# A change to a kernel

A Trainium2 kernel in raw Bass. Each change is traced through the code before it is run; then its result is given, and at the end why.

## The inputs

From the reference program:

~~~python
kernel_name = 'mk_adaln_ffn_d1_seqx_r8_f2ea4c'
~~~

The reference program's inputs, by name, type and shape:

~~~text
x: float32 [32, 32, 256]
itok_B_0_6: int32 [32]
L0_cond_W: float32 [256, 256]
L0_cond_A: float32 [8, 16, 256]
L0_cond_Bm: float32 [8, 256, 16]
L0_cond_scalings: float32 [8]
L0_ffn_w_gate: float32 [8, 256]
L0_ffn_w1: float32 [8, 704, 256]
L0_ffn_w2: float32 [8, 256, 704]
L0_ffn_w3: float32 [8, 704, 256]
~~~

## The kernel

This version passes the check below. Parts that the changes do not touch are left out, as marked.

~~~python
from contextlib import ExitStack
import concourse.bass as bass
from concourse import mybir
P = 128
TOKENS = 1024
DIM = 256
KC = DIM // P
HALF = 512
HALVES = TOKENS // HALF
BATCH, SEQ = 32, 32
ADAPTERS, RANK = 8, 16
EXPERTS = 8
HIDDEN = 704
FULL = HIDDEN // P
TAIL = HIDDEN - FULL * P
TILES = TOKENS // P
PAIRS = EXPERTS // 2
TOP = 2
IN_HALF = TILES // HALVES
ITEM_COLS = 2 * KC * P
TAILS_AT = FULL * ITEM_COLS
DOWN_AT = TAILS_AT + KC * 2 * TAIL
W_COLS = DOWN_AT + FULL * DIM
STACK_AT = W_COLS
HI_COLS = W_COLS + DIM
SLOT_COLS = HI_COLS + W_COLS
RING = 4
RING_SHIFT = 2
PIECES = [slice(0, 2 * ITEM_COLS), slice(2 * ITEM_COLS, DOWN_AT), slice(DOWN_AT, W_COLS)]
HI_PIECES = [PIECES[0], PIECES[1], slice(DOWN_AT, HI_COLS)]
RAW_LOADS = [16, 16, 48]
PK_A = 0
PK_W = PK_A + KC * P
PK_B = PK_W + KC * DIM
PK_G = PK_B + DIM
PK_S = PK_G + KC * EXPERTS
PK_COLS = PK_S + 1
SLOTS = (TOP * TOKENS + EXPERTS * (P - 1)) // P
STEPS = 3
ITEMS = SLOTS * STEPS
WIDTH = [4 * P, 4 * P, 3 * P]
UNITS = [2 * P, 2 * P, P + TAIL]
CHOICES = TOP * TILES
SELECTED = 1
GU_BANKS = 4
HBUFS = 3
WARM_UP = 11
DIRECT = 2
SENT = SLOTS - DIRECT
PER_WORD = 6
WORDS = (SLOTS + 1) // PER_WORD
BITS = 4
GATHERED = 3
EARLY_SENDS = 5
LATE_SLOTS = (1, GATHERED + 1)
FIRST_TILES = 4
LOADED = [(GATHERED + 1, 6), (6, 10), (10, 14), (14, SLOTS)]
SCATTERED = {4: (0, 2), 5: (2, 4), 6: (4, 5), 7: (5, 7)}
PACE = 42
SHARES_AT = ITEMS - 22
SHARE_PARTS = 6
SHARES_BEHIND = 12
STAGED = 1
STAGED_LOW = 3
Q_IN = 128.0
LUT_MIN = -128.0
EXP_POLY = [1.2659316303564871e-11, 9.735014572243017e-09, 6.169693278934574e-06,
            0.0031588352285325527, 1.2130615711212158, 310.5437927246094, 39749.59375]
KEY_OFFSET = 8.0 * (1 - LUT_MIN / 2)
ROUND_SIGNED = 1.5 * 2.0 ** 23
ROUND_POSITIVE = 2.0 ** 23
ALU = mybir.AluOpType
ACT = mybir.ActivationFunctionType
# ... lines 74 to 79 left out
AX_X = mybir.AxisListType.X
def moe_kernel(nc, x_dram, pack_dram, idx_dram, w_dram, wtail_dram, comb_dram, out_dram):
    c_dram = nc.dram_tensor("cond_rows", (TOKENS, DIM), F32, kind="Internal").ap()
    xs_dram = nc.dram_tensor("slot_rows", (SLOTS * P, DIM), F32, kind="Internal").ap()
    y_dram = nc.dram_tensor("expert_rows", (TOP * TOKENS + SLOTS * P, DIM), F32, kind="Internal").ap()
    share_dram = nc.dram_tensor("shares", (P * TOP * TILES, 1), F32, kind="Internal").ap()
    with ExitStack() as ctx:
        def sb(name, shape, dt=F32):
            return ctx.enter_context(nc.sbuf_tensor(name, shape, dt))
        def ps(name):
            return ctx.enter_context(nc.psum_tensor(name, [P, HALF], F32))
        def sem(name):
            return ctx.enter_context(nc.semaphore(name))
        zeros = sb("zeros", [P, P], F32R)
        ident = sb("ident", [P, P])
        before = sb("before", [P, P], F16)
# ... lines 96 to 134 left out
        weight = sb("weight", [P, CHOICES])
# ... lines 136 to 154 left out
        with ExitStack() as early:
            def sb_early(name, shape, dt=F32):
                return early.enter_context(nc.sbuf_tensor(name, shape, dt))
# ... lines 158 to 171 left out
        with ExitStack() as under:
            at_low = ((STAGED_LOW + RING_SHIFT) % RING) * SLOT_COLS + HI_COLS
            under.enter_context(nc.sbuf_tensor("under_raw_low", [P, at_low], F32))
            raw_low = under.enter_context(nc.sbuf_tensor("raw_low", [P, W_COLS], F32))
        w_all = sb("w_all", [P, RING * SLOT_COLS], F32R)
        y_back = rows[:, 0:TOP * TILES, :].rearrange("p (k t) d -> p k t d", k=TOP)
        picks = logits[:, :].rearrange("p (t r) -> p t r", r=P)
        x_back = raw[:, 0:KC * TOKENS].rearrange("p (c t) -> p c t", c=KC)
        out_sb = raw[:, KC * TOKENS:2 * KC * TOKENS].rearrange("p (c t) -> p c t", c=KC)
# ... lines 181 to 187 left out
        gu = [ps(f"gu{i}") for i in range(GU_BANKS)]
# ... lines 189 to 196 left out
        pool_step = sem("pool_step")
# ... lines 198 to 247 left out
        h_hi_ready = sem("h_hi_ready")
        h_lo_ready = sem("h_lo_ready")
        down_done = sem("down_done")
        y_out = sem("y_out")
        scattered = sem("scattered")
        x_back_in = sem("x_back_in")
        y_in = [sem(f"y_in{i}") for i in range(HALVES)]
        y1_scaled = sem("y1_scaled")
        mixed = sem("mixed")
        weight_ready = sem("weight_ready")
        rows_zeroed = sem("rows_zeroed")
        share_out = sem("share_out")
        share_at_ready = sem("share_at_ready")
        share_in = sem("share_in")
        places_ready = sem("places_ready")
        y_hi_ready = sem("y_hi_ready")
        joined = sem("joined")
        out_ready = sem("out_ready")
        out_stored = sem("out_stored")
        def tok_of(h):
            return slice(h * HALF, (h + 1) * HALF)
        def as_f32(ap):
            return ap.bitcast(F32)
        def ring_at(e):
            return ((e + RING_SHIFT) % RING) * SLOT_COLS
        def hi_part(e, cols):
            return w_all[:, ring_at(e) + cols.start:ring_at(e) + cols.stop]
        def lo_part(e, cols):
            return w_all[:, ring_at(e) + HI_COLS + cols.start:ring_at(e) + HI_COLS + cols.stop]
        def stack_part(e, part):
            return w_all[part, ring_at(e) + STACK_AT:ring_at(e) + STACK_AT + DIM]
        def from_raw(e):
            return stage if e == STAGED else raw_low if e == STAGED_LOW else raw
        def raw_tail(e, part=slice(0, P)):
            return raw_low_tail[part, :] if e == STAGED_LOW else from_raw(e)[part, W_COLS:HI_COLS]
        def landed_of(e):
            return stage_in if e == STAGED else raw_low_in if e == STAGED_LOW else raw_in
        def in_raw_before(e):
            return 0 if e == STAGED + 1 else STAGED_LOW - 1 if e == STAGED_LOW + 1 else e - 1
        def turn_of(e):
            return 0 if e in (STAGED, STAGED_LOW) else e - (e > STAGED) - (e > STAGED_LOW)
        def turned_at(s):
            return 2 if s + 1 in LATE_SLOTS else 1
        LOW_HALF = slice(0, TAIL)
        def step_of(i):
            return i // STEPS, i % STEPS
# ... lines 294 to 301 left out
        def _(sp):
            for kc in range(KC):
                sp.dma_start(x[:, kc, 0:HALF], x_dram[:, kc, 0:HALF]).then_inc(x_in[kc], 16)
            sp.dma_start(x[:, :, HALF:], x_dram[:, :, HALF:]).then_inc(x_in[2], 16)
            def raw_weights(e):
                landed = landed_of(e)
                for k, cols in enumerate(PIECES):
                    if turn_of(e) and k < 2:
                        sp.wait_ge(raw_free[k], turn_of(e))
                    elif turn_of(e):
                        sp.wait_ge(w_ready, in_raw_before(e) + 1)
                    if e == STAGED + 1 and k == 1:
                        sp.wait_ge(rows_in[1], 16)
                    sp.dma_start(from_raw(e)[:, cols], w_dram[e, :, cols]).then_inc(landed[k], 16)
                for half in range(2):
                    sp.dma_start(raw_tail(e, slice(half * TAIL, (half + 1) * TAIL)),
                                 wtail_dram[e // 2, (e % 2) * TAIL:(e % 2 + 1) * TAIL, :]).then_inc(landed[2], 16)
            raw_weights(0)
            sp.wait_ge(zeros_ready, 1)
            sp.dma_start(xs_dram[LOADED[0][0] * P:, :].rearrange("(p r) (h d) -> p (r h) d", p=P, h=KC),
                         as_f32(zeros[:, :]).unsqueeze(1).broadcast_to(
                             [P, (SLOTS - LOADED[0][0]) * KC, P])).then_inc(slots_zeroed, 16)
            raw_weights(1)
            raw_weights(2)
            sp.wait_ge(xt_done, 1)
            raw_weights(STAGED_LOW)
            def slot_rows(g):
                first, stop = LOADED[g]
                sp.dma_start(rows[:, first:stop, :],
                             xs_dram[first * P:stop * P, :].rearrange("(s p) d -> p s d", p=P)).then_inc(loaded[g], 16)
            for i in range(2):
                sp.wait_ge(c_sent[i], 16 * TOP * FIRST_TILES)
            slot_rows(0)
            sp.wait_ge(w_ready, STAGED + 1)
            for g in range(1, len(LOADED)):
                slot_rows(g)
            sp.dma_start(y_dram[0:TOP * TOKENS, :].rearrange("(p r) (h d) -> p (r h) d", p=P, h=KC),
                         as_f32(zeros[:, :]).unsqueeze(1).broadcast_to(
                             [P, TOP * TILES * KC, P])).then_inc(rows_zeroed, 16)
            for e in range(4, EXPERTS):
                raw_weights(e)
            sp.wait_ge(w_ready, EXPERTS)
            sp.dma_start(x_back, x_dram[:, :, :]).then_inc(x_back_in, 16)
            sp.wait_ge(scattered, 16 * SENT)
            back = y_dram[0:TOP * TOKENS, :].rearrange("(k h p t) d -> k h p t d", k=TOP, h=HALVES, p=P)
            for h in range(HALVES):
                for k in range(TOP):
                    sp.dma_start(y_back[:, k, h * IN_HALF:(h + 1) * IN_HALF, :], back[k, h]).then_inc(y_in[h], 16)
            for b in range(KC * HALVES):
                sp.wait_ge(out_ready, b + 1)
                h, c = b // KC, b % KC
                sp.dma_start(out_dram[:, c, tok_of(h)], out_sb[:, c, tok_of(h)]).then_inc(out_stored, 16)
            sp.wait_ge(out_stored, 16 * KC * HALVES)
        @block.gpsimd
        def _(pool):
# ... lines 357 to 389 left out
            def gather(s):
                nc.gpsimd.indirect_dma_start(
                    out=rows[:, s, :], out_offset=None, in_=c_dram[:, :],
                    in_offset=bass.IndirectOffsetOnAxis(ap=src_i[:, s:s + 1], axis=0)).then_inc(rows_in[s], 16)
            def low(e, k):
                cols = PIECES[k]
                return nc.gpsimd.tensor_tensor(lo_part(e, cols), from_raw(e)[:, cols], as_f32(hi_part(e, cols)),
                                               ALU.subtract)
            def tail_low(e):
                stack = stack_part(e, LOW_HALF)
                return nc.gpsimd.tensor_tensor(stack, raw_tail(e, LOW_HALF), as_f32(stack), ALU.subtract)
            def send(n):
                t, k = n // TOP, n % TOP
                j = k * TILES + t
                pool.wait_ge(c_out, t // 2 + 1)
                nc.gpsimd.indirect_dma_start(
                    out=xs_dram[:, :], out_offset=bass.IndirectOffsetOnAxis(ap=pos_i[:, j:j + 1], axis=0),
                    in_=c_rows[:, t, :], in_offset=None).then_inc(c_sent[t // FIRST_TILES], 16)
            pool.wait_ge(pos_ready, 1)
            pool.wait_ge(slots_zeroed, 16)
            for n in range(EARLY_SENDS):
                send(n)
            pool.wait_ge(src_ready, 1)
            pool.wait_ge(c_stored, 16 * (TILES // 2))
            for s in range(1, GATHERED + 1):
                gather(s)
            for n in range(EARLY_SENDS, CHOICES):
                send(n)
            def scatter(s):
                pool.wait_ge(dst_ready, 1)
                pool.wait_ge(rows_zeroed, 16)
                pool.wait_ge(y_out, s + 1)
                nc.gpsimd.indirect_dma_start(
                    out=y_dram[:, :], out_offset=bass.IndirectOffsetOnAxis(ap=dst_i[:, s:s + 1], axis=0),
                    in_=rows[:, s, :], in_offset=None).then_inc(scattered, 16)
            def beside_piece(e, k):
                if e in SCATTERED and SCATTERED[e][0] + k < SCATTERED[e][1]:
                    scatter(SCATTERED[e][0] + k)
            pool.wait_ge(w_ready, 2)
            for e in (2, 3):
                for k in range(len(PIECES)):
                    pool.wait_ge(whi_ready, len(PIECES) * e + k + 1)
                    ins = low(e, k)
                    if k < 2 and from_raw(e) is raw:
# ... lines 434 to 436 left out
            for e in range(RING, EXPERTS):
                pool.wait_ge(slots_ready, 1)
                last = nc.gpsimd.value_load(ends_i[0:1, e - RING:e - RING + 1], min_val=1, max_val=SLOTS)
                pool.wait_ge(down_done, last * STEPS)
                pool.sem_inc(ring_free, 1)
                pool.wait_ge(ring_free, e - RING + 1)
                def high(k):
                    pool.wait_ge(raw_in[k], RAW_LOADS[k] * (turn_of(e) + 1))
                    nc.gpsimd.tensor_copy(hi_part(e, HI_PIECES[k]), raw[:, HI_PIECES[k]]).then_inc(whi_step, 1)
                high(0)
                for k in range(len(PIECES)):
                    if k < 2:
                        high(k + 1)
                    steps += 1
                    pool.wait_ge(whi_step, steps)
                    ins = low(e, k)
                    if k < 2:
# ... lines 454 to 457 left out
            nc.gpsimd.iota(tokens, [[HALF, HALVES], [1, IN_HALF], [IN_HALF, P]], base=0, channel_multiplier=0,
                           allow_small_or_imprecise_dtypes=True).then_inc(pool_step, 1)
            for s in range(SCATTERED[EXPERTS - 1][1], SENT):
                pool.wait_ge(hid_done, s + PACE)
                scatter(s)
                if s == SHARES_BEHIND:
                    pool.wait_ge(share_at_ready, 1)
                    pool.wait_ge(share_out, 16 * TOP)
                    for l in range(DIRECT):
                        nc.gpsimd.indirect_dma_start(
                            out=share[:, l:l + 1], out_offset=None, in_=share_dram[:, :],
                            in_offset=bass.IndirectOffsetOnAxis(ap=share_at[:, l:l + 1], axis=0)).then_inc(share_in, 16)
            pool.wait_ge(pool_step, 4)
            for l in range(DIRECT):
                nc.gpsimd.tensor_scalar(hot_out[:, l, :], tokens, place[:, l:l + 1], None,
                                        ALU.is_equal).then_inc(places_ready, 1)
        @block.scalar
        def _(act):
            act.dma_start(pack[:, 0:PK_W], pack_dram[:, 0:PK_W]).then_inc(pack_a_in, 16)
            act.dma_start(pack[:, PK_W:], pack_dram[:, PK_W:]).then_inc(pack_in, 16)
            act.dma_start(idx[:, :], idx_dram[:, :]).then_inc(idx_in, 16)
            nc.scalar.preload_act_table(ACT.Silu)
            def copy(out, in_):
                return nc.scalar.activation(out, in_, ACT.Copy)
            def expert_hi(e, k):
                act.wait_ge(landed_of(e)[k], RAW_LOADS[k] * (turn_of(e) + 1))
                if k == 2 and e == STAGED_LOW:
                    copy(hi_part(e, PIECES[k]), from_raw(e)[:, PIECES[k]])
                    copy(stack_part(e, slice(0, P)), raw_tail(e)).then_inc(whi_ready, 1)
                else:
                    copy(hi_part(e, HI_PIECES[k]), from_raw(e)[:, HI_PIECES[k]]).then_inc(whi_ready, 1)
            def c_copy(b):
                act.wait_ge(c_done, b + 1)
                copy(c_rows[:, 2 * b:2 * b + 2, :].rearrange("p t d -> p (t d)"), gu[b][:, :]).then_inc(c_out, 1)
                act.wait_ge(c_out, b + 1)
                h, at = 2 * b // IN_HALF, 2 * b % IN_HALF
                act.dma_start(c_dram.rearrange("(h p t) d -> p h t d", h=HALVES, p=P)[:, h, at:at + 2, :],
                              c_rows[:, 2 * b:2 * b + 2, :]).then_inc(c_stored, 16)
# ... lines 496 to 504 left out
            act.wait_ge(turned, 2)
            copy(b_t[:, :, :].rearrange("p a b -> p (a b)"), gu[3][:, 0:DIM]).then_inc(turned_out, 1)
            act.wait_ge(xa_masked, 1)
            copy(xa_hi[0][:, :], xa[0][:, :]).then_inc(xa_hi_ready, 1)
# ... lines 509 to 516 left out
            for h in range(HALVES):
                act.wait_ge(logits_made, h + 1)
                copy(logits[:, tok_of(h)], logits_at[h]).then_inc(logits_out, 1)
            expert_hi(0, 1)
            c_copy(0)
# ... lines 522 to 528 left out
            def silu(i):
                s, j = step_of(i)
                act.wait_ge(gu_done, i + 1)
                bank = gu[i % GU_BANKS]
                if j < 2:
                    nc.scalar.activation(sg[i % 2][:, :].rearrange("p (a b) -> p a b", b=P),
                                         bank[:, :].rearrange("p (a k b) -> p a k b", k=2, b=P)[:, :, 0, :],
                                         ACT.Silu).then_inc(silu_done, 1)
                else:
                    nc.scalar.activation(sg[i % 2][:, 0:P], bank[:, 0:P], ACT.Silu)
                    nc.scalar.activation(sg[i % 2][:, P:P + TAIL], bank[:, 2 * P:2 * P + TAIL],
                                         ACT.Silu).then_inc(silu_done, 1)
            def slot_hi(s):
                act.wait_ge(xt_done, s + 1)
                copy(xs_hi[s % 2][:, :], xt[:, 0:DIM]).then_inc(xs_hi_ready, 1)
            def hidden_hi(i):
                act.wait_ge(ht_done, i + 1)
                copy(h_hi[i % HBUFS][:, :], ht[i % 2][:, 0:2 * P]).then_inc(h_hi_ready, 1)
            def scale_first(b):
                act.wait_ge(y_in[2 * b // IN_HALF], 16 * TOP)
                for t in (2 * b, 2 * b + 1):
                    nc.scalar.activation(y_back[:, 0, t, :], y_back[:, 0, t, :], ACT.Copy,
                                         scale=weight[:, t:t + 1]).then_inc(y1_scaled, 1)
            def direct_hi(s):
                act.wait_ge(down_done, STEPS * (s + 1))
                act.wait_ge(share_in, 16 * DIRECT)
                nc.scalar.activation(y_hi[:, s - SENT, :], ya[:, 0:DIM], ACT.Copy,
                                     scale=share[:, s - SENT:s - SENT + 1]).then_inc(y_hi_ready, 1)
            slot_hi(0)
            for i in range(ITEMS + 1):
                s, j = step_of(i)
                if i < ITEMS:
                    silu(i)
                if j == turned_at(s) and s + 1 < SLOTS:
                    slot_hi(s + 1)
                if i == ITEMS:
                    scale_first(0)
                    scale_first(1)
                if i >= 1:
                    hidden_hi(i - 1)
                if 3 <= i < 6:
                    expert_hi(2, i - 3)
                if 6 <= i < 9:
                    if i > 6:
                        act.wait_ge(c_sent[i - 7], 16 * TOP * FIRST_TILES)
                    expert_hi(3, i - 6)
                if i == SHARES_AT + SHARE_PARTS:
                    act.wait_ge(weight_ready, 1)
                    for k in range(TOP):
                        act.dma_start(share_dram[k * TOKENS:(k + 1) * TOKENS, :].rearrange(
                            "(h p t) o -> p h (t o)", h=HALVES, p=P),
                            weight[:, k * TILES:(k + 1) * TILES].rearrange("p (h t) -> p h t", h=HALVES)
                        ).then_inc(share_out, 16)
                if j == 1 and SENT <= s - 1:
                    direct_hi(s - 1)
            scale_first(2)
            direct_hi(SLOTS - 1)
            scale_first(3)
        @block.vector
        def _(dve):
            steps = [0]
            def chain(ins):
                steps[0] += 1
                ins.then_inc(dve_step, 1)
                dve.wait_ge(dve_step, steps[0])
            def beside(ins):
                steps[0] += 1
                ins.then_inc(dve_step, 1)
            def pk_lo_part(cols, count):
                dve.wait_ge(pk_hi_ready, count)
                nc.vector.tensor_tensor(pk_lo[:, cols], pack[:, cols], as_f32(pk_hi[:, cols]),
                                        ALU.subtract).then_inc(pk_lo_ready, 1)
            def x_lo_part(kc, tok, count):
                dve.wait_ge(x_hi_ready, count)
                nc.vector.tensor_tensor(x_lo[:, kc, tok], x[:, kc, tok], as_f32(x_hi[:, kc, tok]),
                                        ALU.subtract).then_inc(x_lo_ready, 1)
            nb = HALF // SEQ
            def mask_part(h):
                dve.wait_ge(xa_done, h + 1)
                nc.vector.tensor_tensor(
                    xa[h][:, :].rearrange("p (b s) -> p b s", s=SEQ),
                    ht[h][:, :].rearrange("p (b s) -> p b s", s=SEQ),
                    adapter_mask[:, h * nb:(h + 1) * nb].unsqueeze(2).broadcast_to([P, nb, SEQ]),
                    ALU.mult).then_inc(xa_masked, 1)
            def xa_lo_part(h):
                dve.wait_ge(xa_hi_ready, h + 1)
                nc.vector.tensor_tensor(xa_lo[h][:, :], xa[h][:, :], as_f32(xa_hi[h][:, :]),
                                        ALU.subtract).then_inc(xa_lo_ready, 1)
            def first_lo(half):
                cols = slice(half * ITEM_COLS, (half + 1) * ITEM_COLS)
                dve.wait_ge(whi_ready, 1)
                return nc.vector.tensor_tensor(lo_part(0, cols), raw[:, cols], as_f32(hi_part(0, cols)), ALU.subtract)
            pk_lo_part(slice(0, PK_W), 1)
            for kc in range(KC):
                x_lo_part(kc, slice(0, HALF), kc + 1)
            dve.wait_ge(consts_ready, 1)
            chain(nc.vector.tensor_scalar(adapter_i[:, :], adapter_i[:, :], 4, None, ALU.arith_shift_right))
            beside(nc.vector.tensor_copy(adapter_f[:, :], adapter_i[:, :]))
            dve.wait_ge(idx_in, 16)
            chain(nc.vector.tensor_copy(idx_f[:, :], idx[:, :]))
            dve.wait_ge(pack_in, 16)
            chain(nc.vector.tensor_scalar(adapter_mask[:, :], idx_f[:, :], adapter_f[:, :],
                                          pack[:, PK_S:PK_S + 1], ALU.is_equal, ALU.mult))
            mask_part(0)
            x_lo_part(slice(0, KC), slice(HALF, TOKENS), KC + 1)
            xa_lo_part(0)
            dve.wait_ge(g_hi_ready, 1)
            nc.vector.tensor_tensor(g_both[:, :, EXPERTS:2 * EXPERTS], g_at.rearrange("p (c e) -> p c e", e=EXPERTS),
                                    as_f32(g_both[:, :, 0:EXPERTS]), ALU.subtract).then_inc(g_lo_ready, 1)
# ... lines 638 to 642 left out
            def full(i):
                return rt[:, i, :]
            def by_tile(ap):
                return ap.rearrange("p (t e) -> p t e", e=EXPERTS)
            def spread(i):
                return rs[:, i, :].unsqueeze(2).broadcast_to([P, TILES, EXPERTS])
# ... lines 649 to 714 left out
            def tokens_of_rows():
                dve.wait_ge(src_done, 1)
                chain(nc.vector.tensor_copy(code[:, :], ht[1][:, 0:SLOTS + 1]))
                chain(nc.vector.tensor_scalar(second[:, :], code[:, :], TOKENS + 0.5, float(TOKENS),
                                              ALU.is_gt, ALU.mult))
                chain(nc.vector.scalar_tensor_tensor(token[:, :], code[:, :], 1.0, second[:, :],
                                                     ALU.max, ALU.subtract))
                nc.vector.tensor_scalar(src_i[:, :], token[:, :], 1.0, None, ALU.subtract).then_inc(src_ready, 1)
            def destinations():
                chain(nc.vector.scalar_tensor_tensor(spare[:, :], code[:, :], 0.0, spare_row[:, :],
                                                     ALU.is_equal, ALU.mult))
                nc.vector.scalar_tensor_tensor(dst_i[:, :], code[:, :], 1.0, spare[:, :],
                                               ALU.subtract, ALU.add).then_inc(dst_ready, 1)
                last = slice(SENT, SLOTS)
                beside(nc.vector.scalar_tensor_tensor(place[:, :], code[:, last], 1.0, second[:, last],
                                                      ALU.subtract, ALU.subtract))
                nc.vector.tensor_scalar(share_at[:, :], code[:, last], 1.0, 1.0,
                                        ALU.max, ALU.subtract).then_inc(share_at_ready, 1)
            def expert_lo(e, k):
                cols = PIECES[k]
                dve.wait_ge(whi_ready, len(PIECES) * e + k + 1)
                return nc.vector.tensor_tensor(lo_part(e, cols), from_raw(e)[:, cols], as_f32(hi_part(e, cols)),
                                               ALU.subtract)
            parts = [slice(0, 512), slice(512, 1024), slice(1024, 1536), slice(1536, 2048), slice(2048, DOWN_AT)]
            def second_lo(n):
                dve.wait_ge(whi_ready, len(PIECES) * STAGED + (1 if n < 2 else 2))
                return nc.vector.tensor_tensor(lo_part(STAGED, parts[n]), stage[:, parts[n]],
                                               as_f32(hi_part(STAGED, parts[n])), ALU.subtract)
            def expert_tail_lo(e):
                stack = stack_part(e, LOW_HALF)
                return nc.vector.tensor_tensor(stack, raw_tail(e, LOW_HALF), as_f32(stack), ALU.subtract)
            def slot_lo(s):
                dve.wait_ge(xs_hi_ready, s + 1)
                nc.vector.tensor_tensor(xs_lo[s % 2][:, :], xt[:, 0:DIM],
                                        as_f32(xs_hi[s % 2][:, :]), ALU.subtract).then_inc(xs_lo_ready, 1)
            def hidden(i):
                s, j = step_of(i)
                dve.wait_ge(silu_done, i + 1)
                bank = gu[i % GU_BANKS]
                if j < 2:
                    nc.vector.tensor_tensor(hid[i % HBUFS][:, :].rearrange("p (a b) -> p a b", b=P),
                                            bank[:, :].rearrange("p (a k b) -> p a k b", k=2, b=P)[:, :, 1, :],
                                            sg[i % 2][:, :].rearrange("p (a b) -> p a b", b=P),
                                            ALU.mult).then_inc(hid_done, 1)
                else:
                    nc.vector.tensor_tensor(hid[i % HBUFS][:, 0:P], bank[:, P:2 * P], sg[i % 2][:, 0:P], ALU.mult)
                    nc.vector.tensor_tensor(
                        hid[i % HBUFS][:, P:2 * P].rearrange("p (a b) -> p a b", b=TAIL),
                        bank[:, 2 * P + TAIL:3 * P].unsqueeze(1).broadcast_to([P, 2, TAIL]),
                        sg[i % 2][:, P:P + TAIL].unsqueeze(1).broadcast_to([P, 2, TAIL]),
                        ALU.mult).then_inc(hid_done, 1)
            def hidden_lo(i):
                dve.wait_ge(h_hi_ready, i + 1)
                nc.vector.tensor_tensor(h_lo[i % HBUFS][:, :], ht[i % 2][:, 0:2 * P], as_f32(h_hi[i % HBUFS][:, :]),
                                        ALU.subtract).then_inc(h_lo_ready, 1)
            def slot_out(s):
                if s < SENT:
                    dve.wait_ge(down_done, STEPS * (s + 1))
                    nc.vector.tensor_copy(rows[:, s, :], ya[:, 0:DIM]).then_inc(y_out, 1)
                else:
                    dve.wait_ge(y_hi_ready, s - SENT + 1)
                    nc.vector.scalar_tensor_tensor(y_lo[:, s - SENT, :], ya[:, 0:DIM],
                                                   share[:, s - SENT:s - SENT + 1], as_f32(y_hi[:, s - SENT, :]),
                                                   ALU.mult, ALU.subtract).then_inc(y_out, 1)
            def mix(b):
                for t in (2 * b, 2 * b + 1):
                    dve.wait_ge(y1_scaled, t + 1)
                    nc.vector.scalar_tensor_tensor(y_back[:, 1, t, :], y_back[:, 1, t, :],
                                                   weight[:, TILES + t:TILES + t + 1], y_back[:, 0, t, :],
                                                   ALU.mult, ALU.add).then_inc(mixed, 1)
            def weights_of_choices(part):
                by_choice = weight[:, :].rearrange("p (k t) -> p k t", t=TILES)
                if part == 0:
                    chain(nc.vector.tensor_scalar(full(poly), full(z), EXP_POLY[0], None, ALU.mult))
                    for c in EXP_POLY[1:3]:
                        chain(nc.vector.scalar_tensor_tensor(full(poly), full(poly), c, full(z), ALU.add, ALU.mult))
                if part == 1:
                    for c in EXP_POLY[3:-1]:
                        chain(nc.vector.scalar_tensor_tensor(full(poly), full(poly), c, full(z), ALU.add, ALU.mult))
                if part == 2:
                    chain(nc.vector.tensor_scalar(full(poly), full(poly), EXP_POLY[-1], -0.5, ALU.add, ALU.add))
                    chain(nc.vector.tensor_scalar(full(poly), full(poly), ROUND_POSITIVE, ROUND_POSITIVE,
                                                  ALU.add, ALU.subtract))
                    chain(nc.vector.tensor_reduce(rs[:, total, :], by_tile(full(poly)), AX_X, ALU.add))
                if part == 3:
                    chain(nc.vector.tensor_scalar(rs[:, total, :], rs[:, total, :], 1.0, None, ALU.max))
                    beside(nc.vector.reciprocal(rs[:, most, :], rs[:, total, :]))
                    chain(nc.vector.tensor_tensor(masked[:, :, :], mask[:, :, :],
                                                  full(poly).unsqueeze(1).broadcast_to([P, TOP, TILES * EXPERTS]),
                                                  ALU.mult))
                if part == 4:
                    chain(nc.vector.tensor_reduce(weight[:, :],
                                                  masked[:, :, :].rearrange("p k (t e) -> p (k t) e", e=EXPERTS),
                                                  AX_X, ALU.add))
                    chain(nc.vector.tensor_tensor(by_choice, by_choice,
                                                  rs[:, most, :].unsqueeze(1).broadcast_to([P, TOP, TILES]),
                                                  ALU.mult))
                    chain(nc.vector.tensor_tensor(weight_sum[:, :], weight[:, 0:TILES], weight[:, TILES:], ALU.add))
                if part == 5:
                    chain(nc.vector.reciprocal(rs[:, total, :], weight_sum[:, :]))
                    nc.vector.tensor_tensor(by_choice, by_choice,
                                            rs[:, total, :].unsqueeze(1).broadcast_to([P, TOP, TILES]),
                                            ALU.mult).then_inc(weight_ready, 1)
            expert_lo(0, 1).then_inc(raw_free[1], 1)
            expert_lo(0, 2)
# ... lines 820 to 823 left out
            for i in range(ITEMS + 2):
                s, j = step_of(i)
                if i < ITEMS:
                    hidden(i)
                if i == 0:
                    second_lo(1).then_inc(second_ready, 1)
                if i == 5:
                    destinations()
                if j == turned_at(s) and s + 1 < SLOTS:
                    slot_lo(s + 1)
                if i == ITEMS:
                    dve.wait_ge(weight_ready, 1)
                    mix(0)
                    mix(1)
                if 1 <= i <= ITEMS:
                    hidden_lo(i - 1)
                if i == 1:
                    second_lo(2)
                if i == 2:
                    second_lo(3)
                    second_lo(4).then_inc(second_ready, 1)
                if i == 3:
                    expert_lo(1, 2)
                    expert_tail_lo(1).then_inc(w_ready, 1)
                if i >= 4 and j == 1:
                    slot_out(s - 1)
                if SHARES_AT <= i < SHARES_AT + SHARE_PARTS:
                    weights_of_choices(i - SHARES_AT)
                if i == ITEMS:
                    mix(2)
            mix(3)
            dve.wait_ge(x_back_in, 16)
            for b in range(KC * HALVES):
                h, c = b // KC, b % KC
                dve.wait_ge(joined, b + 1)
                nc.vector.tensor_tensor(out_sb[:, c, tok_of(h)], gu[b][:, :], x_back[:, c, tok_of(h)],
                                        ALU.add).then_inc(out_ready, 1)
        @block.tensor
        def _(pe):
            wide_zeros = zeros[:, :].unsqueeze(1).broadcast_to([P, HALF // P, P])
            pe.wait_ge(zeros_ready, 1)
            for _ in range(WARM_UP):
                nc.tensor.matmul(ya[:, :], zeros[:, :], wide_zeros, start=True, stop=True)
            def small(at, width, kc_step, kc):
                cols = slice(at + kc * kc_step, at + kc * kc_step + width)
                return pk_hi[:, cols], pk_lo[:, cols]
# ... lines 870 to 880 left out
            def adapters_lo(h):
                tok = tok_of(h)
                for kc in range(KC):
                    pe.wait_ge(x_lo_ready, kc + 1 if h == 0 else KC + 1)
                    last = nc.tensor.matmul(ht[h][:, :], small(PK_A, P, P, kc)[0], x_lo[:, kc, tok],
                                            start=False, stop=kc == KC - 1)
                last.then_inc(xa_done, 1)
# ... lines 888 to 909 left out
            def base(t):
                tok = slice(t * P, (t + 1) * P)
                for kc in range(KC):
                    w_h, w_l = small(PK_W, DIM, DIM, kc)
                    for n, (v, w) in enumerate(((x_hi, w_h), (x_hi, w_l), (x_lo, w_h))):
                        nc.tensor.matmul(c_bank[t], v[:, kc, tok], w, start=t % 2 == 0 and kc == n == 0, stop=False,
                                         skip_group_check=True)
            def low_rank(t):
                h, at = t // (TILES // HALVES), t % (TILES // HALVES)
                tok = slice(at * P, (at + 1) * P)
                w_h, w_l = small(PK_B, DIM, 0, 0)
                nc.tensor.matmul(c_bank[t], xa_hi[h][:, tok], w_h, start=False, stop=False, skip_group_check=True)
                nc.tensor.matmul(c_bank[t], xa_hi[h][:, tok], w_l, start=False, stop=False, skip_group_check=True)
                return nc.tensor.matmul(c_bank[t], xa_lo[h][:, tok], w_h, start=False, stop=t % 2 == 1,
                                        skip_group_check=True)
            def logits_of_x(h):
                for kc in range(KC):
                    for n, v in enumerate((x_hi, x_lo)):
                        nc.tensor.matmul(logits_at[h], g_both[:, kc, :], v[:, kc, tok_of(h)],
                                         start=kc == n == 0, stop=False)
            def logits_of_xa(h):
                nc.tensor.matmul(logits_at[h], g_both[:, KC, :], xa_hi[h][:, :], start=False, stop=False)
                return nc.tensor.matmul(logits_at[h], g_both[:, KC, :], xa_lo[h][:, :], start=False, stop=True)
            def turn_logits(h):
                pe.wait_ge(logits_out, h + 1)
                for t in range(h * TILES // HALVES, (h + 1) * TILES // HALVES):
                    last = nc.tensor.transpose(turned_logits[:, 2 * EXPERTS * t:2 * EXPERTS * (t + 1)],
                                               logits[0:2 * EXPERTS, t * P:(t + 1) * P],
                                               ident[0:2 * EXPERTS, 0:2 * EXPERTS])
                return last
# ... lines 940 to 953 left out
            def conditioned(b):
                for t in (2 * b, 2 * b + 1):
                    base(t)
                for t in (2 * b, 2 * b + 1):
                    last = low_rank(t)
                last.then_inc(c_done, 1)
# ... lines 960 to 989 left out
            def turn_slot(s):
                if s <= GATHERED:
                    pe.wait_ge(rows_in[s], 16)
                for g, (first, _) in enumerate(LOADED):
                    if s == first:
                        pe.wait_ge(loaded[g], 16)
                for kc in range(KC):
                    last = nc.tensor.transpose(xt[:, kc * P:(kc + 1) * P], rows[:, s, kc * P:(kc + 1) * P], ident[:, :])
                last.then_inc(xt_done, 1)
            def moving(at, offset, count):
                cols = w_all[:, bass.ds(at + offset, count * 2 * P)]
                return cols.rearrange("p (a b) -> p a b", b=2 * P)[:, :, 0:P]
            def gate_up(i, at):
                s, j = step_of(i)
                if j == 0:
                    pe.wait_ge(xs_hi_ready, s + 1)
                if i < GU_BANKS:
                    pe.wait_ge(c_out, i + 1)
                out = gu[i % GU_BANKS][:, 0:WIDTH[j]]
                n = WIDTH[j] // P
                first = j * 2 * ITEM_COLS
                stay_hi, stay_lo = xs_hi[s % 2], xs_lo[s % 2]
                for kc in range(KC):
                    for part in (HI_COLS, 0):
                        nc.tensor.matmul(out, stay_hi[:, kc * P:(kc + 1) * P], moving(at, part + first + kc * P, n),
                                         start=kc == 0 and part == HI_COLS, stop=False)
                if j == 1 and (s == 0 or (s + 1) % PER_WORD == 0) and s + 1 < SLOTS:
                    word[(s + 1) // PER_WORD] = load_word((s + 1) // PER_WORD)
                if j == 2 and s + 1 < SLOTS:
                    at_of[s + 1] = slot_code(s + 1)
                if j == 0:
                    pe.wait_ge(xs_lo_ready, s + 1)
                for kc in range(KC):
                    last = nc.tensor.matmul(out, stay_lo[:, kc * P:(kc + 1) * P], moving(at, first + kc * P, n),
                                            start=False, stop=kc == KC - 1)
                last.then_inc(gu_done, 1)
            def turn_hidden(i):
                pe.wait_ge(hid_done, i + 1)
                for q in range(2):
                    last = nc.tensor.transpose(ht[i % 2][:, q * P:(q + 1) * P], hid[i % HBUFS][:, q * P:(q + 1) * P],
                                               ident[:, :])
                last.then_inc(ht_done, 1)
            def down(i, at):
                s, j = step_of(i)
                pe.wait_ge(h_lo_ready, i + 1)
                if s and j == 0:
                    pe.wait_ge(y_out, s)
                out = ya[:, 0:DIM]
                for q in range(2):
                    stay_hi = h_hi[i % HBUFS][:, q * P:(q + 1) * P]
                    stay_lo = h_lo[i % HBUFS][:, q * P:(q + 1) * P]
                    if j == 2 and q == 1:
                        w_stack = w_all[:, bass.ds(at + STACK_AT, DIM)]
                        nc.tensor.matmul(out, stay_hi, w_stack, start=False, stop=False)
                        last = nc.tensor.matmul(out, stay_lo, w_stack, start=False, stop=True)
                    else:
                        cols = DOWN_AT + (2 * j + q) * DIM
                        w_h = w_all[:, bass.ds(at + cols, DIM)]
                        w_l = w_all[:, bass.ds(at + HI_COLS + cols, DIM)]
                        nc.tensor.matmul(out, stay_hi, w_l, start=j == q == 0, stop=False)
                        nc.tensor.matmul(out, stay_hi, w_h, start=False, stop=False)
                        last = nc.tensor.matmul(out, stay_lo, w_h, start=False, stop=False)
                last.then_inc(down_done, 1)
            def load_word(w):
                if w == 0:
                    pe.wait_ge(slots_ready, 1)
                return nc.tensor.value_load(words[0:1, w:w + 1], min_val=0, max_val=(1 << (BITS * PER_WORD)) - 1)
            def slot_code(s):
                code = pe.snap((word[s // PER_WORD] >> (BITS * (s % PER_WORD))) & ((1 << BITS) - 1))
                return code, pe.snap(((code + (RING_SHIFT - 1)) & (RING - 1)) * SLOT_COLS)
            def join_part(b, l, part, first=False, last=False):
                h, c = b // KC, b % KC
                return nc.tensor.matmul(gu[b][:, :], part[:, l, c * P:(c + 1) * P], hot_out[:, l, tok_of(h)],
                                        start=first, stop=last, skip_group_check=True)
            def join(b, l, first=False):
                join_part(b, l, y_hi, first=first)
                join_part(b, l, y_lo)
            def turn_sent(t):
                pe.wait_ge(mixed, t + 1)
                for c in range(KC):
                    b = t // (TILES // HALVES) * KC + c
                    at = t % (TILES // HALVES) * P
                    last = nc.tensor.matmul(gu[b][:, at:at + P], y_back[:, 1, t, c * P:(c + 1) * P], ident[:, :],
                                            is_transpose=True, start=False, stop=False, skip_group_check=True)
                    if t == TILES - 1:
                        last.then_inc(joined, 1)
            word = {}
            at_of = {0: (1, ring_at(0))}
            for i in range(ITEMS + 2):
                s, j = step_of(i)
                if i < ITEMS:
                    if i < 2:
                        pe.wait_ge(raw_free[i], 1)
                    if 0 <= i - STEPS < 2:
                        pe.wait_ge(second_ready, i - STEPS + 1)
                    gate_up(i, at_of[s][1])
                if j == turned_at(s) and s + 1 < SLOTS:
                    turn_slot(s + 1)
                if i == ITEMS:
                    pe.wait_ge(places_ready, DIRECT)
                    pe.wait_ge(y_out, SENT + 1)
                    for b in range(1, KC * HALVES):
                        join(b, 0, first=True)
                if 1 <= i <= ITEMS:
                    turn_hidden(i - 1)
                if j == 2 and 0 < s < SLOTS - 1:
                    pe.wait_ge(w_ready, at_of[s + 1][0])
                if i == ITEMS + 1:
                    join(0, 0, first=True)
                if i >= 2:
                    if i == 2:
                        pe.wait_ge(w_ready, 1)
                    if i == 2 + STEPS:
                        pe.wait_ge(w_ready, STAGED + 1)
                    down(i - 2, at_of[(i - 2) // STEPS][1])
            for t in range(TILES // HALVES):
                turn_sent(t)
            pe.wait_ge(y_hi_ready, DIRECT)
            for b in range(KC):
                join_part(b, DIRECT - 1, y_hi)
            pe.wait_ge(y_out, SLOTS)
            for b in range(KC):
                join_part(b, DIRECT - 1, y_lo, last=True).then_inc(joined, 1)
            for b in range(KC, KC * HALVES):
                join_part(b, DIRECT - 1, y_hi)
                join_part(b, DIRECT - 1, y_lo)
            for t in range(TILES // HALVES, TILES):
                turn_sent(t)
def kernel(**inputs):
    import numpy as np
    import concourse.bacc as bacc
    from concourse.bass_utils import run_bass_kernel_spmd
    def chunked(a):
        return a.reshape(KC, P, *a.shape[1:]).swapaxes(0, 1)
    x = np.asarray(inputs["x"]).reshape(TOKENS, DIM)
    scal = np.repeat(np.asarray(inputs["L0_cond_scalings"]), RANK).reshape(P, 1)
    pack = np.concatenate([
        chunked(np.asarray(inputs["L0_cond_A"]).reshape(ADAPTERS * RANK, DIM).T).reshape(P, KC * P),
        chunked(np.asarray(inputs["L0_cond_W"]).T).reshape(P, KC * DIM),
        np.asarray(inputs["L0_cond_Bm"]).transpose(0, 2, 1).reshape(ADAPTERS * RANK, DIM),
        chunked(np.asarray(inputs["L0_ffn_w_gate"]).T).reshape(P, KC * EXPERTS),
        scal], axis=1)
    w1, w2, w3 = (np.asarray(inputs[f"L0_ffn_w{i}"]) for i in (1, 2, 3))
    body = FULL * P
    gate, up = w1.transpose(0, 2, 1), w3.transpose(0, 2, 1)
    full = np.stack([gate[:, :, :body], up[:, :, :body]])
    full = full.reshape(2, EXPERTS, KC, P, FULL, P).transpose(1, 3, 4, 0, 2, 5).reshape(EXPERTS, P, TAILS_AT)
    tails = np.concatenate([gate[:, :, body:], up[:, :, body:]], axis=2)
    tails = tails.reshape(EXPERTS, KC, P, 2 * TAIL).transpose(0, 2, 1, 3).reshape(EXPERTS, P, KC * 2 * TAIL)
    dn = w2.transpose(0, 2, 1)
    dn_full = dn[:, :body].reshape(EXPERTS, FULL, P, DIM).transpose(0, 2, 1, 3).reshape(EXPERTS, P, FULL * DIM)
    arrays = {
        "x_t": chunked(x.T),
        "small_weights": pack,
        "adapter_of_batch": np.broadcast_to(np.asarray(inputs["itok_B_0_6"]), (P, BATCH)),
        "expert_weights": np.concatenate([full, tails, dn_full], axis=2),
        "tail_down_weights": dn[:, body:].reshape(PAIRS, P, DIM),
    }
    arrays = {k: np.ascontiguousarray(v) for k, v in arrays.items()}
    nc = bacc.Bacc("TRN2", target_bir_lowering=False, num_devices=1)
    args = [nc.dram_tensor(k, v.shape, mybir.dt.from_np(v.dtype), kind="ExternalInput").ap()
            for k, v in arrays.items()]
    comb_dram = nc.dram_tensor("combine_t", (EXPERTS, TOKENS), F32, kind="Internal").ap()
    out = nc.dram_tensor("out_t", (P, KC, TOKENS), F32, kind="ExternalOutput").ap()
    moe_kernel(nc, *args, comb_dram, out)
    got = run_bass_kernel_spmd(nc, [arrays], core_ids=[0]).results[0]["out_t"]
    return got.transpose(1, 0, 2).reshape(DIM, TOKENS).T.reshape(BATCH, SEQ, DIM)
~~~

## The check

Each version is built for the chip and then run in the instruction-level simulator with its race detector on. The run must end, and the outputs must be finite and agree with the reference within bounds. A version can fail by a data race, a semaphore race, a deadlock, NaN or inf, wrong values, a read of memory that it has not written, or a refusal by the build. The simulator fills memory that was never written with NaN and refuses most reads of bytes that still belong to an earlier tile. The race detector takes semaphore waits and drains, with what follows from them, as order. Queue order serves between TensorE's matmuls and transposes, except in the row-tile case below; on another engine it does not order a compute instruction's write after an earlier compute instruction's read, whatever the distance. It also counts as data races, when nothing orders them, two engines on one PSUM bank and 32-partition quadrant, reads included; two matmuls from different row tiles of one tiling mode into one bank and quadrant; and two Pool instructions in which different Q7 cores both read or both write the same 16 partitions, the cores being counted from each operand's start partition. A wait on an engine's compute instruction covers its earlier compute instructions. Most reads of SBUF or PSUM bytes last written under another tensor's name are refused, padding included.

## Change 1, to the kernel above

~~~diff
--- before.py
+++ after.py
@@ -60,6 +60,7 @@
 SHARES_AT = ITEMS - 22
 SHARE_PARTS = 6
 SHARES_BEHIND = 12
+POOL_MIXES = (IN_HALF + 1, IN_HALF + 3)
 STAGED = 1
 STAGED_LOW = 3
 Q_IN = 128.0
@@ -471,6 +472,16 @@
             for l in range(DIRECT):
                 nc.gpsimd.tensor_scalar(hot_out[:, l, :], tokens, place[:, l:l + 1], None,
                                         ALU.is_equal).then_inc(places_ready, 1)
+            pool.wait_ge(weight_ready, 1)
+            pool.wait_ge(y_in[1], 16 * TOP)
+            for t in POOL_MIXES:
+                nc.gpsimd.tensor_scalar(y_back[:, 1, t, :], y_back[:, 1, t, :], weight[:, TILES + t:TILES + t + 1],
+                                        None, ALU.mult).then_inc(pool_step, 1)
+            for n, t in enumerate(POOL_MIXES):
+                pool.wait_ge(pool_step, 5 + n)
+                pool.wait_ge(y1_scaled, t + 1)
+                nc.gpsimd.tensor_tensor(y_back[:, 1, t, :], y_back[:, 1, t, :], y_back[:, 0, t, :],
+                                        ALU.add).then_inc(mixed, 1)
         @block.scalar
         def _(act):
             act.dma_start(pack[:, 0:PK_W], pack_dram[:, 0:PK_W]).then_inc(pack_a_in, 16)
@@ -561,11 +572,11 @@
                     silu(i)
                 if j == turned_at(s) and s + 1 < SLOTS:
                     slot_hi(s + 1)
+                if i >= 1:
+                    hidden_hi(i - 1)
                 if i == ITEMS:
                     scale_first(0)
                     scale_first(1)
-                if i >= 1:
-                    hidden_hi(i - 1)
                 if 3 <= i < 6:
                     expert_hi(2, i - 3)
                 if 6 <= i < 9:
@@ -581,8 +592,8 @@
                         ).then_inc(share_out, 16)
                 if j == 1 and SENT <= s - 1:
                     direct_hi(s - 1)
+            direct_hi(SLOTS - 1)
             scale_first(2)
-            direct_hi(SLOTS - 1)
             scale_first(3)
         @block.vector
         def _(dve):
@@ -776,12 +787,16 @@
                     nc.vector.scalar_tensor_tensor(y_lo[:, s - SENT, :], ya[:, 0:DIM],
                                                    share[:, s - SENT:s - SENT + 1], as_f32(y_hi[:, s - SENT, :]),
                                                    ALU.mult, ALU.subtract).then_inc(y_out, 1)
-            def mix(b):
-                for t in (2 * b, 2 * b + 1):
-                    dve.wait_ge(y1_scaled, t + 1)
-                    nc.vector.scalar_tensor_tensor(y_back[:, 1, t, :], y_back[:, 1, t, :],
-                                                   weight[:, TILES + t:TILES + t + 1], y_back[:, 0, t, :],
-                                                   ALU.mult, ALU.add).then_inc(mixed, 1)
+            def mix(t):
+                dve.wait_ge(y1_scaled, t + 1)
+                nc.vector.scalar_tensor_tensor(y_back[:, 1, t, :], y_back[:, 1, t, :],
+                                               weight[:, TILES + t:TILES + t + 1], y_back[:, 0, t, :],
+                                               ALU.mult, ALU.add).then_inc(mixed, 1)
+            def add_x(b):
+                h, c = b // KC, b % KC
+                dve.wait_ge(joined, b + 1)
+                nc.vector.tensor_tensor(out_sb[:, c, tok_of(h)], gu[b][:, :], x_back[:, c, tok_of(h)],
+                                        ALU.add).then_inc(out_ready, 1)
             def weights_of_choices(part):
                 by_choice = weight[:, :].rearrange("p (k t) -> p k t", t=TILES)
                 if part == 0:
@@ -831,12 +846,12 @@
                     destinations()
                 if j == turned_at(s) and s + 1 < SLOTS:
                     slot_lo(s + 1)
+                if 1 <= i <= ITEMS:
+                    hidden_lo(i - 1)
                 if i == ITEMS:
                     dve.wait_ge(weight_ready, 1)
-                    mix(0)
-                    mix(1)
-                if 1 <= i <= ITEMS:
-                    hidden_lo(i - 1)
+                    for t in range(IN_HALF):
+                        mix(t)
                 if i == 1:
                     second_lo(2)
                 if i == 2:
@@ -849,15 +864,12 @@
                     slot_out(s - 1)
                 if SHARES_AT <= i < SHARES_AT + SHARE_PARTS:
                     weights_of_choices(i - SHARES_AT)
-                if i == ITEMS:
-                    mix(2)
-            mix(3)
             dve.wait_ge(x_back_in, 16)
-            for b in range(KC * HALVES):
-                h, c = b // KC, b % KC
-                dve.wait_ge(joined, b + 1)
-                nc.vector.tensor_tensor(out_sb[:, c, tok_of(h)], gu[b][:, :], x_back[:, c, tok_of(h)],
-                                        ALU.add).then_inc(out_ready, 1)
+            mix(IN_HALF)
+            add_x(0)
+            mix(IN_HALF + 2)
+            for b in range(1, KC * HALVES):
+                add_x(b)
         @block.tensor
         def _(pe):
             wide_zeros = zeros[:, :].unsqueeze(1).broadcast_to([P, HALF // P, P])
@@ -1064,15 +1076,11 @@
             def join(b, l, first=False):
                 join_part(b, l, y_hi, first=first)
                 join_part(b, l, y_lo)
-            def turn_sent(t):
-                pe.wait_ge(mixed, t + 1)
-                for c in range(KC):
-                    b = t // (TILES // HALVES) * KC + c
-                    at = t % (TILES // HALVES) * P
-                    last = nc.tensor.matmul(gu[b][:, at:at + P], y_back[:, 1, t, c * P:(c + 1) * P], ident[:, :],
-                                            is_transpose=True, start=False, stop=False, skip_group_check=True)
-                    if t == TILES - 1:
-                        last.then_inc(joined, 1)
+            def turn_sent(t, c):
+                b = t // IN_HALF * KC + c
+                at = t % IN_HALF * P
+                return nc.tensor.matmul(gu[b][:, at:at + P], y_back[:, 1, t, c * P:(c + 1) * P], ident[:, :],
+                                        is_transpose=True, start=False, stop=False, skip_group_check=True)
             word = {}
             at_of = {0: (1, ring_at(0))}
             for i in range(ITEMS + 2):
@@ -1085,16 +1093,13 @@
                     gate_up(i, at_of[s][1])
                 if j == turned_at(s) and s + 1 < SLOTS:
                     turn_slot(s + 1)
-                if i == ITEMS:
-                    pe.wait_ge(places_ready, DIRECT)
-                    pe.wait_ge(y_out, SENT + 1)
-                    for b in range(1, KC * HALVES):
-                        join(b, 0, first=True)
                 if 1 <= i <= ITEMS:
                     turn_hidden(i - 1)
                 if j == 2 and 0 < s < SLOTS - 1:
                     pe.wait_ge(w_ready, at_of[s + 1][0])
                 if i == ITEMS + 1:
+                    pe.wait_ge(places_ready, DIRECT)
+                    pe.wait_ge(y_out, SENT + 1)
                     join(0, 0, first=True)
                 if i >= 2:
                     if i == 2:
@@ -1102,8 +1107,12 @@
                     if i == 2 + STEPS:
                         pe.wait_ge(w_ready, STAGED + 1)
                     down(i - 2, at_of[(i - 2) // STEPS][1])
-            for t in range(TILES // HALVES):
-                turn_sent(t)
+            for b in range(1, KC * HALVES):
+                join(b, 0, first=True)
+            for t in range(IN_HALF):
+                pe.wait_ge(mixed, t + 1)
+                for c in range(KC):
+                    turn_sent(t, c)
             pe.wait_ge(y_hi_ready, DIRECT)
             for b in range(KC):
                 join_part(b, DIRECT - 1, y_hi)
@@ -1113,8 +1122,11 @@
             for b in range(KC, KC * HALVES):
                 join_part(b, DIRECT - 1, y_hi)
                 join_part(b, DIRECT - 1, y_lo)
-            for t in range(TILES // HALVES, TILES):
-                turn_sent(t)
+            pe.wait_ge(mixed, TILES)
+            for c in range(KC):
+                for t in range(IN_HALF, TILES):
+                    last = turn_sent(t, c)
+                last.then_inc(joined, 1)
 def kernel(**inputs):
     import numpy as np
     import concourse.bacc as bacc
~~~

### Trace

1. The diff, hunk by hunk.
- Constants: `POOL_MIXES = (IN_HALF + 1, IN_HALF + 3)`. `TILES` = 8 and `HALVES` = 2, so `IN_HALF` = 4 and the tuple is (5, 7).
- Pool tail: two `tensor_scalar` on `y_back[:, 1, t, :]` incrementing `pool_step`, then two `tensor_tensor` adds incrementing `mixed`; new waits on `weight_ready`, `y_in[1]`, `pool_step` and `y1_scaled`.
- ACT: `hidden_hi(i - 1)` moves before `scale_first(0)`, `scale_first(1)`; `direct_hi(SLOTS - 1)` moves before `scale_first(2)`.
- DVE helpers: `mix` takes a tile; `add_x(b)` is the old closing loop body.
- DVE loop: `hidden_lo` moves before the mixes; `mix(0..3)` run at `i == ITEMS`. Afterwards come `mix(4)`, `add_x(0)`, `mix(6)` and `add_x(1..3)`.
- PE: `turn_sent(t, c)` loses its wait and increment. Joins for banks 1..3 move after the loop; the waits on `places_ready` and `y_out` move to `i == ITEMS + 1`. First-half turns wait `mixed` 1..4; second-half turns wait `mixed` 8 and increment `joined` once per c.

2. Numbers. `SLOTS` = (2048 + 8·127)//128 = 23, `ITEMS` = 69, `SENT` = 21. Trip i = 69 has s = 23, j = 0; i = 70 has s = 23, j = 1.

3. Are the Pool operands legal and written? `y_back` is a view of `rows` in SBUF. `weight[:, TILES + t:TILES + t + 1]` is a [P, 1] scalar, the form `place[:, l:l + 1]` already has on Pool. Plane 1, tiles 4..7, is loaded by the DMAs that increment `y_in[1]`; two DMAs make 32, and `pool.wait_ge(y_in[1], 16 * TOP)` waits for exactly the total. `weight` is final at `weight_ready`. Closed by those two waits.

4. Does `pool_step` still count correctly? The earlier wait is `pool.wait_ge(pool_step, 4)`, so the first scale makes 5 and the second 6. Nothing in the printed lines makes another engine increment it. The add for t = 5 waits 5 and `y1_scaled` 6; that for t = 7 waits 6 and `y1_scaled` 8. Each add reads its own scaled tile and the tile of plane 0 that ACT finished. DVE handles 0..3, 4 and 6, so no tile of plane 1 has two mixers. All these accesses start at partition 0, so a core keeps to its own partitions. The data on Pool closes.

5. Can the moved PE joins meet a gate bank still in use? `join(0, 0, first=True)` at i = 70 writes `gu[0]`, last used by item 68. `turn_hidden(68)` at i = 69 has waited `hid_done` 69, which covers items 65, 66 and 67 in banks 1, 2 and 3 too. The operand `y_lo` of slot 21 comes from `slot_out(21)` at i = 67, giving `y_out` 22 = `SENT + 1`; `hot_out` is covered by `places_ready`. Closed.

6. Does the DVE reorder make a cycle? `hidden_lo(68)` precedes the mixes, so PE can do `down(68)`. `mix(0..3)` need ACT's `scale_first(0)` and `(1)`, which need `y_in[0]`, which needs 21 scatters; Pool's last scatter needs `y_out` 21 and `hid_done` 62. All precede i = 69 on DVE. `mix(4)` needs `y1_scaled` 5, reached after `direct_hi(22)`, which needs only `down_done` 69 and the shares. `add_x(0)` needs `joined` 1: `mixed` 4, `y_hi_ready` 2 and `y_out` 23, the last from `slot_out(22)` at i = 70, before `mix(4)`. `mix(6)` then lets `mixed` reach 8. No cycle.

7. Does `joined` match its readers? PE increments for b = 0 and 1 at `join_part(b, DIRECT - 1, y_lo, last=True)`, then after four turns for c = 0 (bank 2) and c = 1 (bank 3). `add_x(b)` waits b + 1. While DVE reads banks 0 and 1, PE writes 2 and 3; while it reads 2, PE writes 3. `joined` has one incrementer. Closed.

8. Is `ya` safe under ACT's new order? `direct_hi(22)` waits `down_done` 69; `slot_out(22)` waits `y_hi_ready` 2. DVE reads `ya` after ACT, and PE writes it no more. Closed.

9. Can different increments meet a `mixed` wait? Formerly DVE alone raised it, tile by tile, so value t + 1 meant tiles 0..t. Now DVE raises it six times and Pool twice. The PE lines are `pe.wait_ge(mixed, t + 1)` for t = 0..3, followed by reads of `y_back[:, 1, t, ...]`. Those are right only if the first four increments are DVE's.

10. What holds Pool's increment back? For t = 5 it needs `y1_scaled` 6, `weight_ready`, `y_in[1]` and its own steps. ACT reaches `y1_scaled` 6 after `scale_first(0)`, `scale_first(1)`, `direct_hi(22)` and `scale_first(2)`. `direct_hi(22)` waits `down_done` 69 and `share_in`. So the question is whether `down_done` 69 implies `mix(3)`.

11. `down(68)` at i = 70 waits `h_lo_ready` 69, from `hidden_lo(68)`. After the diff that stands before `for t in range(IN_HALF): mix(t)` on DVE, so it completes with none of the mixes run. PE's other late waits are `y_out` 22, raised at i = 67, and `places_ready`, raised by Pool. ACT waits for no DVE mix and for nothing PE does after the downs. Nor does Pool read `mixed` or `joined`.

12. A permitted schedule: DVE finishes `hidden_lo(68)` and mixes 0, 1 and 2, and stalls ahead of `mix(3)`. ACT has `y1_scaled` 4; PE finishes `down(68)`; ACT runs `direct_hi(22)` and `scale_first(2)`, giving 6; Pool adds tile 5 and raises `mixed` from 3 to 4. PE's wait for 4 passes and it transposes tile 3 unmixed. With a longer stall, Pool's increments can meet the waits for 1 and 2 also. The engines are independent processors, as the Trainium skill's architecture page states, and only semaphores order them; no semaphore orders these.

13. Is the usual timing a defence? DVE's four mixes probably end before Pool's add, since ACT has a further slot and two tiles to do. That makes values likely right, but not ordered: the increments of DVE and Pool on `mixed` are concurrent, and partial counts are waited on. The last wait, `mixed` 8, is the total and would be sound alone.

14. Weighing. Operands, PSUM banks, `joined`, `pool_step` and progress close. The waits on `mixed` at 1..4 do not: two unordered engines' increments can meet them. An unordered read of `y_back[:, 1, 3, :]` against `mix(3)` follows from it, but the ambiguous count comes first. The forecast is a semaphore race on `mixed`, with a data race on `y_back` as the lesser possibility.

Verdict before the run: it fails with a semaphore race (chance of passing: 10 in 100).

### Result

The version failed with a semaphore race.

~~~text
SemaphoreRace: Pool (I-535) increments semaphore 181:mixed from 5 to 6 and is not ordered after PE (I-6254)'s wait for it >= 1, which can be met by DVE (I-1537) (incremented it to 1) and also by this update: on hardware the wait may pass after either.
~~~

## Trying a fix

Steps 9 and 12 found this fault: Pool's update of `mixed`, here from 5 to 6, can stand in for DVE's first increment at PE's wait for 1. Pool's adds need their own count; `mixed` then has DVE alone as incrementer.

~~~diff
--- before.py
+++ after.py
@@ -256,4 +256,5 @@
         y1_scaled = sem("y1_scaled")
         mixed = sem("mixed")
+        pool_mixed = sem("pool_mixed")
         weight_ready = sem("weight_ready")
         rows_zeroed = sem("rows_zeroed")
@@ -482,5 +483,5 @@
                 pool.wait_ge(y1_scaled, t + 1)
                 nc.gpsimd.tensor_tensor(y_back[:, 1, t, :], y_back[:, 1, t, :], y_back[:, 0, t, :],
-                                        ALU.add).then_inc(mixed, 1)
+                                        ALU.add).then_inc(pool_mixed, 1)
         @block.scalar
         def _(act):
@@ -1123,5 +1124,6 @@
                 join_part(b, DIRECT - 1, y_hi)
                 join_part(b, DIRECT - 1, y_lo)
-            pe.wait_ge(mixed, TILES)
+            pe.wait_ge(mixed, TILES - len(POOL_MIXES))
+            pe.wait_ge(pool_mixed, len(POOL_MIXES))
             for c in range(KC):
                 for t in range(IN_HALF, TILES):
~~~

DVE raises `mixed` in order for tiles 0 to 3, 4 and 6, so the waits for 1 to 4 name their tiles and 6 is the total. Pool's two adds bring `pool_mixed` to 2, so the second-half turns stay covered. One more semaphore is taken; number 181 leaves likely room under 256. No wait joins a cycle. The remaining risk is a fault that the first race hid in the reordered tail. Chance of passing: 88 in 100.

The patched version passed the check.

The pass confirms that the counts now agree and that the race detector finds nothing further in the reordered tail; the patched version was not run on a chip. The patch cures the fault: `mixed` counts DVE's six mixes, `pool_mixed` Pool's two. The second half of the turns still waits for all eight tiles, so neither an overlap nor a part of the change is given up. No hunk was tested alone.

## Why change 1 failed

The rule: an increment that a wait did not count, but which could also meet it, is a race when it is ordered neither after that wait nor after the increments which the wait counted. Pool's adds are ordered after neither. Before the change DVE alone raised `mixed`, in tile order, so each partial count named its tiles.

A chip could be harmed: if DVE lagged, Pool's increment would let PE transpose a tile of `y_back[:, 1, t, :]` not yet mixed. In the simulated run the order was harmless; the bad order was not run.

The trace in hindsight. The forecast of a semaphore race on `mixed` was right. Steps 9 to 12 decided it, and they hold. Step 13's "DVE's four mixes probably end before Pool's add" agrees with the message, in which Pool's update follows five others. The result settles the doubt over whether ordinary timing excuses the race: it does not. The possible unmixed read in step 14 was not reported; the patched version rules it out, since `mixed` then counts DVE alone.

To carry over. When part of a loop's work moves to another engine, check every wait on the semaphore it raises: a partial count, one below the total, names particular finished work only while every other increment that could meet the wait is ordered after the wait or after the increments which it counts.
